# A change to a kernel

A Trainium2 kernel in raw Bass. Each change is traced through the code before it is run; then its result is given, and at the end why.

## The inputs

The reference program's inputs, by name, type and shape:

~~~text
L0_attn_x: float32 [8, 1024, 256]
L0_attn_w_attn: float32 [256, 768]
L0_attn_w_proj: float32 [256, 256]
L0_ffn_router_weight: float32 [64, 256]
L0_ffn_expert_bias: float32 [64]
L0_ffn_w1: float32 [64, 256, 128]
L0_ffn_w2: float32 [64, 128, 256]
L0_ffn_sw1: float32 [512, 256]
L0_ffn_sw2: float32 [256, 512]
L1_attn_W_qkv: float32 [256, 768]
L1_attn_b_qkv: float32 [768]
L1_attn_W_out: float32 [256, 256]
L1_attn_b_out: float32 [256]
L1_ffn_router_w: float32 [256, 8]
L1_ffn_router_bias: float32 []
L1_ffn_gate_w: float32 [8, 256, 128]
L1_ffn_up_w: float32 [8, 256, 128]
L1_ffn_down_w: float32 [8, 128, 256]
L1_ffn_s_gate_w: float32 [256, 512]
L1_ffn_s_up_w: float32 [256, 512]
L1_ffn_s_down_w: float32 [512, 256]
~~~

## The kernel

This version passes the check below. Parts that the changes do not touch are left out, as marked.

~~~python
import concourse.bass as bass
from concourse import mybir
from contextlib import ExitStack
fp32 = mybir.dt.float32
f32r = mybir.dt.float32r
bf16 = mybir.dt.bfloat16
u32 = mybir.dt.uint32
i32 = mybir.dt.int32
ALU = mybir.AluOpType
ACT = mybir.ActivationFunctionType
AX = mybir.AxisListType
B, T, C = 8, 1024, 256
N = B * T
NH, HD = 16, 16
P = 128
KC = C // P
BLK = 512
TPB = BLK // P
NBLK = N // BLK
GH = 4
NG = NH // GH
VW = HD + 1
# ... lines 23 to 26 left out
XW = C + E0
EPS = 1e-5
def take(eng, *pairs):
    for sem, n in pairs:
        eng.sem_inc(sem, -n)
class Phase:
    def __init__(self, nc, name):
        self.nc, self.name, self.ctx, self.sems = nc, name, ExitStack(), []
    def sb(self, name, shape, dt=fp32):
        return self.ctx.enter_context(self.nc.sbuf_tensor(f"{self.name}_{name}", shape, dt))
    def ps(self, name, shape, dt=fp32):
        return self.ctx.enter_context(self.nc.psum_tensor(f"{self.name}_{name}", shape, dt))
    def sem(self, name):
        self.sems.append(self.nc.alloc_semaphore(f"{self.name}_{name}"))
        return self.sems[-1]
    def __enter__(self):
        return self
    def __exit__(self, *a):
# ... lines 45 to 50 stand in the diff
        wh = ph.sb("wh", [P, KC, 3 * C], f32r)
        wl = ph.sb("wl", [P, KC, 3 * C], f32r)
        ident = ph.sb("ident", [P, P])
        mhalf = ph.sb("mhalf", [P, TPB])
        x = ph.sb("x", [P, 2, TPB, C])
        st = ph.sb("st", [P, TPB, 6])
        mv = ph.sb("mv", [P, TPB, 2])
# ... lines 58 to 92 stand in the diff
        v_v = v_d.rearrange("(b g j t p) c -> b j t p g c", b=B, g=NG, j=2, t=TPB, p=P)
        def rows(d):
            return d.rearrange("(b c p) (j t) -> b j p c t", b=B, p=P, j=2)
# ... lines 96 to 223 stand in the diff
    NPR = 4
    MBUF = 3
    SR = 4 * HD
# ... lines 227 to 242 left out
        consts = ph.sem("consts")
# ... lines 244 to 310 left out
                def load(g, j):
                    for name, dst, parts in (("qh", qs, (0, 1)), ("ql", qs, (2, 3)),
                                             ("kh", ks, (0, 2)), ("kl", ks, (1, 3))):
                        for r in parts:
                            e.dma_start(dst[r * HD:(r + 1) * HD, j].bitcast(fp32), src_rows[name][g]
                                        ).then_inc(stack_loaded[j], 16)
                    e.dma_start(vs[:, j], v_rows[g]).then_inc(stack_loaded[j], 16)
                    e.dma_start(maxima_row(j), zero[:]).then_inc(stack_loaded[j], 16)
# ... lines 319 to 522 left out
class Chain:
    def __init__(self, eng, sem):
        self.eng, self.sem, self.n = eng, sem, 0
    def __call__(self, ins):
        ins.then_inc(self.sem, 1)
        self.n += 1
        self.eng.wait_ge(self.sem, self.n)
    def settle(self):
        self(self.eng.drain())
    def close(self):
        if self.n:
            take(self.eng, (self.sem, self.n))
        self.n = 0
def identity(e, step, ident):
    step(e.memset(ident[:], 0.0))
    step(e.affine_select(out=ident[:], in_=ident[:], compare_op=ALU.not_equal, fill=1.0, base=0,
                         pattern=[[-1, ident.shape[0]]], channel_multiplier=1))
def split_weights(e, step, wf, wh, wl):
    step(e.tensor_copy(wh[:], wf[:]))
    step(e.tensor_tensor(wl[:], wf[:], wh[:].bitcast(fp32), ALU.subtract))
def parts3(ah, al, bh, bl):
    return ((ah, bh), (ah, bl), (al, bh))
def product(e, out, lhs, rhs, n_k, first=True, last=True, **kw):
    terms = [(a(k), b(k)) for k in range(n_k) for a, b in parts3(lhs[0], lhs[1], rhs[0], rhs[1])]
    for n, (a, b) in enumerate(terms):
        i = e.matmul(out, a, b, start=first and n == 0, stop=last and n == len(terms) - 1, **kw)
    return i
def variance(e, step, src, st, mv, ve, var_ready):
    for t in range(TPB):
        e.bn_stats(st[:, t], src[:, t])
    step.settle()
    for t in range(TPB):
        e.bn_aggr(mv[:, t], st[:, t])
    step.settle()
    e.tensor_scalar(ve[:], mv[:, :, 1], EPS, None, ALU.add).then_inc(var_ready, 1)
def scaling(e, mv, rs, nmr, rstd_ready, signal):
# ... lines 559 to 586 stand in the diff
        wf = ph.sb("wf", [P, KC, C + E])
        wh = ph.sb("wh", [P, KC, C + E], f32r)
        wl = ph.sb("wl", [P, KC, C + E], f32r)
        rbias = ph.sb("rbias", [P, NB])
        ident = ph.sb("ident", [P, P])
        mhalf = ph.sb("mhalf", [P, TPB])
# ... lines 593 to 599 left out
        st = ph.sb("st", [P, 2, TPB, 6])
        mv = ph.sb("mv", [P, 2, TPB, 2])
        ve = ph.sb("ve", [P, 2, TPB])
        rs = ph.sb("rs", [P, 2, TPB])
# ... lines 604 to 606 left out
        xn = ph.sb("xn", [P, 2, TPB, XW])
        xh = ph.sb("xh", [P, 2, KC, BLK], f32r)
        xl = ph.sb("xl", [P, 2, KC, BLK], f32r)
        sc = ph.sb("sc", [P, TPB, E])
        sb = ph.sb("sb", [P, TPB, E + 8 - K])
# ... lines 612 to 618 left out
        t_ps = ph.ps("t_ps", [P, KC, BLK])
# ... lines 620 to 630 left out
        w_loaded = ph.sem("w_loaded")
        pe_consts = ph.sem("pe_consts")
        pool_chain = ph.sem("pool_chain")
        dve_chain = ph.sem("dve_chain")
        o_loaded = [ph.sem(f"o_loaded{j}") for j in range(2)]
        x_loaded = [ph.sem(f"x_loaded{j}") for j in range(2)]
# ... lines 637 to 651 left out
        xn_ready = ph.sem("xn_ready")
        xn_turned = ph.sem("xn_turned")
        xh_ready = ph.sem("xh_ready")
        xl_ready = ph.sem("xl_ready")
# ... lines 656 to 672 left out
        with nc.Block() as block:
            @block.sync
            def _(e):
                def load_o(b, j):
# ... lines 677 to 686 stand in the diff
                        if layer == 0:
                            e.wait_ge(weights_ready, 1)
                            e.dma_start(tiles(xg_d[0:N])[d[0], d[1]], xn[:, d[1]]).then_inc(r_stored[d[1]], 16)
# ... lines 690 to 705 left out
                e.dma_start(rbias[:], rb_d.rearrange("(o n) -> o n", o=1).broadcast_to((P, NB))).then_inc(w_loaded, 16)
                if layer == 1:
                    e.dma_start(ybias[:], yb_d.rearrange("(o n) -> o n", o=1).broadcast_to((P, C))
                                ).then_inc(w_loaded, 16)
                for j in range(2):
# ... lines 711 to 728 stand in the diff
                identity(e, step, ident)
                step(e.memset(mhalf[:], -0.5))
                e.sem_inc(pe_consts, 1)
                step.close()
                def stages(a, b, c, d):
                    if c is not None:
                        e.wait_ge(xvar_ready, 1)
                        e.tensor_tensor(rs[:, 1], ve[:, 1], mhalf[:], ALU.pow).then_inc(xrstd_ready, 1)
                        take(e, (xvar_ready, 1))
                    if b is not None:
# ... lines 739 to 745 stand in the diff
                e.wait_ge(w_loaded, 48 if layer == 0 else 64)
                split_weights(e, step, wf, wh, wl)
# ... lines 748 to 812 left out
                def stages(a, b, c, d):
# ... lines 814 to 831 left out
                    if c is not None:
                        e.wait_ge(xh_ready, 1)
                        e.tensor_tensor(xl[:, c[1]], t_ps[:], xh[:, c[1]].bitcast(fp32), ALU.subtract
# ... lines 835 to 841 stand in the diff
                    e.sem_inc(x_stored[j], X_STORES)
                    e.sem_inc(r_stored[j], R_STORES)
                def stages(a, b, c, d):
# ... lines 845 to 874 left out
                    if c is not None:
                        e.wait_ge(xn_turned, 1)
                        e.activation(xh[:, c[1]], t_ps[:], ACT.Copy).then_inc(xh_ready, 1)
                        take(e, (xn_turned, 1))
                    if d is not None:
# ... lines 880 to 886 stand in the diff
            @block.tensor
            def _(e):
                e.wait_ge(pe_consts, 2)
# ... lines 890 to 896 left out
                def stages(a, b, c, d):
# ... lines 898 to 927 left out
                    if c is not None:
# ... lines 929 to 931 left out
                        take(e, (xn_ready, TPB))
                    if d is not None:
                        e.wait_ge(choice_ready, 1)
                        for t in range(TPB):
# ... lines 936 to 942 stand in the diff
    ROUNDS = CAP // 8
# ... lines 944 to 951 left out
        xh = ph.sb("xh", [P, 2, KC, BLK], f32r)
        xl = ph.sb("xl", [P, 2, KC, BLK], f32r)
# ... lines 954 to 964 left out
        ident = ph.sb("ident", [P, P])
# ... lines 966 to 968 left out
        w_loaded = ph.sem("w_loaded")
        w_split = ph.sem("w_split")
        pool_chain = ph.sem("pool_chain")
        dve_chain = ph.sem("dve_chain")
# ... lines 973 to 983 left out
        x_free = ph.sem("x_free")
# ... lines 985 to 990 left out
        stored = [ph.sem(f"stored{j}") for j in range(2)]
# ... lines 992 to 999 left out
                def load(b, j):
                    e.dma_start(xh[:, j].bitcast(fp32), turned(xh_d)[b, j]).then_inc(loaded[j], 16)
                    e.dma_start(xl[:, j].bitcast(fp32), turned(xl_d)[b, j]).then_inc(loaded[j], 16)
                def store(b, j):
                    e.wait_ge(out_ready, 1)
                    e.sem_inc(y_free, 1)
                    e.dma_start(acc0_v[b, j], out[:, j]).then_inc(stored[j], 16)
                    take(e, (out_ready, 1))
# ... lines 1008 to 1015 left out
                def blocks(first, last):
                    with e.Fori(first, last) as b:
                        reload(b, 0)
                        store(b - 1, 1)
                        reload(b, 1)
                        store(b, 0)
# ... lines 1022 to 1148 left out
def phase_experts(nc, slots, xg_d, w1_d, w2_d, acc0_d, acc1_d):
    PAIRS = E0 // 2
    SETS = 3
    NW = 2 * SETS
# ... lines 1153 to 1162 left out
        ident = ph.sb("ident", [P, P])
        t_ps = ph.ps("t_ps", [P, 2, BLK])
        h_ps = ph.ps("h_ps", [P, 2, BLK])
        y_ps = ph.ps("y_ps", [CAP, 2, BLK])
        pool_chain = ph.sem("pool_chain")
        ident_ready = ph.sem("ident_ready")
        w_loaded = [ph.sem(f"w_loaded{j}") for j in range(NW)]
# ... lines 1170 to 1172 left out
        xt_ready = ph.sem("xt_ready")
# ... lines 1174 to 1188 left out
                def load(expert, buf):
                    e.wait_ge(w_free, 1)
                    e.dma_start(w1[:, buf], w1_d.rearrange("e (k p) f -> e p k f", p=P)[expert]
                                ).then_inc(w_loaded[buf], 16)
                    e.dma_start(w2[:, buf], w2_d[expert]).then_inc(w_loaded[buf], 16)
                    take(e, (w_free, 1))
# ... lines 1195 to 1274 left out
def phase_linear_qkv(nc, x1_d, acc0_d, acc1_d, w_d, bqk_d, bv_d, x2_d, fq_d, fqh_d, fql_d, fkh_d, fkl_d, fkt_d, v_d):
    FE = 1e-4
    with Phase(nc, "lqk") as ph:
        wf = ph.sb("wf", [P, KC, 3 * C])
        wh = ph.sb("wh", [P, KC, 3 * C], f32r)
        wl = ph.sb("wl", [P, KC, 3 * C], f32r)
# ... lines 1281 to 1283 left out
        ident = ph.sb("ident", [P, P])
        mhalf = ph.sb("mhalf", [P, TPB])
# ... lines 1286 to 1290 left out
        st = ph.sb("st", [P, 2, TPB, 6])
        mv = ph.sb("mv", [P, 2, TPB, 2])
        ve = ph.sb("ve", [P, 2, TPB])
# ... lines 1294 to 1301 stand in the diff
        oh = ph.sb("oh", [P, 2, 4, BLK], f32r)
        ol = ph.sb("ol", [P, 2, 4, BLK], f32r)
        kt = ph.sb("kt", [P, 2, 2, TPB, P])
        vo = ph.sb("vo", [P, 2, TPB, NH, VW])
        t_ps = ph.ps("t_ps", [P, 2, BLK])
        qk = ph.ps("qk", [P, 4, BLK])
        vp = ph.ps("vp", [P, TPB, C])
        w_loaded = ph.sem("w_loaded")
        pe_consts = ph.sem("pe_consts")
        ones_ready = ph.sem("ones_ready")
        bias_ready = ph.sem("bias_ready")
        pool_chain = ph.sem("pool_chain")
        dve_chain = ph.sem("dve_chain")
        a_loaded = [ph.sem(f"a_loaded{j}") for j in range(2)]
        x_loaded = [ph.sem(f"x_loaded{j}") for j in range(2)]
# ... lines 1317 to 1325 left out
        xn_ready = ph.sem("xn_ready")
        xn_turned = ph.sem("xn_turned")
        xh_ready = ph.sem("xh_ready")
        xl_ready = ph.sem("xl_ready")
        qk_ready = ph.sem("qk_ready")
# ... lines 1331 to 1333 left out
        oh_ready = ph.sem("oh_ready")
        ol_ready = ph.sem("ol_ready")
# ... lines 1336 to 1338 left out
        v_ready = ph.sem("v_ready")
        vo_ready = ph.sem("vo_ready")
        x2_stored = [ph.sem(f"x2_stored{j}") for j in range(2)]
        stored = [ph.sem(f"stored{j}") for j in range(2)]
        STORES = 16 * (1 + 2 + 4 + 2)
# ... lines 1344 to 1348 left out
        v_v = v_d.rearrange("(b f j t p) c -> b j f p t c", b=B, f=2, j=2, t=TPB)
        with nc.Block() as block:
            @block.sync
            def _(e):
                def load(b, j):
                    e.dma_start(a0[:, j], tiles(acc0_d[0:N])[b, j]).then_inc(a_loaded[j], 16)
                    e.dma_start(a1[:, j], tiles(acc1_d[0:N])[b, j]).then_inc(a_loaded[j], 16)
                    e.dma_start(x1[:, j], tiles(x1_d)[b, j]).then_inc(x_loaded[j], 16)
                def stages(a, b, c):
                    if b is not None:
# ... lines 1359 to 1365 stand in the diff
                        j = c[1]
                        e.wait_ge(phi_ready, 4)
                        e.sem_inc(phi_relayed, 1)
                        e.dma_start(turned(fq_d)[c[0], j], phi[:, j, 0:2]).then_inc(stored[j], 16)
# ... lines 1370 to 1377 left out
                        for f in range(2):
                            e.dma_start(kt_v[c[0], j, f], kt[:, j, f]).then_inc(stored[j], 16)
                        take(e, (phi_ready, 4), (vo_ready, 1), (ol_ready, 4), (kt_ready, 1))
                e.dma_start(wf[:], w_d).then_inc(w_loaded, 16)
                e.dma_start(bqk[:], bqk_d).then_inc(w_loaded, 16)
# ... lines 1383 to 1389 stand in the diff
                identity(e, step, ident)
                step(e.memset(mhalf[:], -0.5))
                e.sem_inc(pe_consts, 1)
# ... lines 1393 to 1395 left out
                def stages(a, b, c):
                    if a is not None:
                        j = a[1]
                        e.wait_ge(a_loaded[j], 32)
                        e.tensor_tensor(a0[:, j], a0[:, j], a1[:, j], ALU.add).then_inc(sum_ready, 1)
                        take(e, (a_loaded[j], 32))
                    if b is not None:
                        e.wait_ge(xvar_ready, 1)
                        e.tensor_tensor(rs[:, 1], ve[:, 1], mhalf[:], ALU.pow).then_inc(xrstd_ready, 1)
                        take(e, (xvar_ready, 1))
                    if a is not None:
                        e.wait_ge(yvar_ready, 1)
                        e.tensor_tensor(rs[:, 0], ve[:, 0], mhalf[:], ALU.pow).then_inc(yrstd_ready, 1)
                        take(e, (yvar_ready, 1))
                    if c is not None:
                        j = c[1]
                        for k in range(4):
                            e.wait_ge(oh_ready, k + 1)
# ... lines 1414 to 1420 stand in the diff
                e.wait_ge(w_loaded, 48)
                step(e.tensor_scalar(wf[:, :, 0:C], wf[:, :, 0:C], HD ** -0.5, None, ALU.mult))
                step(e.tensor_scalar(bqk[:, 0:2], bqk[:, 0:2], HD ** -0.5, None, ALU.mult))
# ... lines 1424 to 1429 left out
                def stages(a, b, c):
# ... lines 1431 to 1446 left out
                    if c is not None:
# ... lines 1448 to 1454 left out
                        e.wait_ge(v_ready, 1)
                        e.tensor_tensor(vo[:, j, :, :, 0:HD], vp[:].rearrange("p t (h d) -> p t h d", d=HD),
                                        bv[:].rearrange("p (h d) -> p h d", d=HD).unsqueeze(1)
                                        .broadcast_to((P, TPB, NH, HD)), ALU.add).then_inc(vo_ready, 1)
# ... lines 1459 to 1468 stand in the diff
                for j in range(2):
                    e.sem_inc(x2_stored[j], 16)
                    e.sem_inc(stored[j], STORES)
# ... lines 1472 to 1479 left out
                def stages(a, b, c):
# ... lines 1481 to 1500 left out
                    if c is not None:
                        exponential(2)
                        high(c[1], 0)
                        exponential(3)
# ... lines 1505 to 1511 stand in the diff
                        high(c[1], 3)
                        e.wait_ge(k_turned, 1)
# ... lines 1514 to 1520 stand in the diff
            @block.tensor
            def _(e):
# ... lines 1523 to 1538 stand in the diff
                            e.wait_ge(xn_ready, t + 1)
                            for k in range(KC):
# ... lines 1541 to 1546 stand in the diff
                        e.wait_ge(phi_relayed, 1)
                        for f in range(2):
                            for t in range(TPB):
                                i = e.transpose(t_ps[:, f, t * P:(t + 1) * P],
# ... lines 1551 to 1557 stand in the diff
    with Phase(nc, "lin") as ph:
        qx = [ph.sb(f"qx{n}", [P, NBUF, F, T], f32r) for n in ("h", "l")]
        kk = [ph.sb(f"kk{n}", [P, NBUF, T], f32r) for n in ("h", "l")]
# ... lines 1561 to 1568 left out
        a_ps = ph.ps("a_ps", [P, 2, F // 2, P])
        b_ps = ph.ps("b_ps", [P, 2, F // 2, P])
        o_ps = ph.ps("o_ps", [P, 2, BLK])
        s_ps = ph.ps("s_ps", [P, F, VW])
        zeroed = ph.sem("zeroed")
        pool_chain = ph.sem("pool_chain")
        dve_chain = ph.sem("dve_chain")
        masks_ready = ph.sem("masks_ready")
        loaded = [ph.sem(f"loaded{j}") for j in range(NBUF)]
# ... lines 1578 to 1587 left out
        rows = {n: d.rearrange("(g p) t -> g p t", p=P) for n, d in
                (("fq", fq_d), ("fqh", fqh_d), ("fql", fql_d), ("fkh", fkh_d), ("fkl", fkl_d))}
        kt_rows = fkt_d.rearrange("(g k p) c -> g p k c", k=KB, p=P)
        v_rows = v_d.rearrange("(g k p) c -> g p k c", k=KB, p=P)
        o_rows = o_d.rearrange("(g s p) (h t) -> g h p s t", s=2, p=P, h=2)
# ... lines 1593 to 1603 stand in the diff
                    e.dma_start(kt[:, j], kt_rows[g]).then_inc(loaded[j], 16)
                    e.dma_start(vs[:, j], v_rows[g]).then_inc(loaded[j], 16)
                def outputs(g):
                    for h in range(2):
                        e.wait_ge(ot_ready, h + 1)
# ... lines 1609 to 1626 stand in the diff
                step(e.memset(own[:], 1.0))
                step(e.affine_select(out=own[:], in_=own[:], compare_op=ALU.is_ge, fill=0.0, base=0,
                                     pattern=[[-HD, F]], channel_multiplier=1))
# ... lines 1630 to 1638 stand in the diff
                for j in range(NBUF):
                    step(e.memset(qx[0][:, j].bitcast(fp32), 0.0))
                    e.sem_inc(zeroed, 1)
                e.wait_ge(masks_ready, 1)
                step.close()
                with e.Fori(0, G):
                    step(e.memset(state[:], 0.0))
# ... lines 1646 to 1707 left out
def phase_gated_ffn(nc, xh_d, xl_d, x3_d, wt_d, weights, out_d):
    NCH = E1 + SF1 // P
# ... lines 1710 to 1712 left out
        wh = [ph.sb(f"wh{n}", [P, KC, NCH * P], f32r) for n in ("g", "u", "d")]
        wl = [ph.sb(f"wl{n}", [P, KC, NCH * P], f32r) for n in ("g", "u", "d")]
        mhalf = ph.sb("mhalf", [P, TPB])
        xh = ph.sb("xh", [P, 2, KC, BLK], f32r)
        xl = ph.sb("xl", [P, 2, KC, BLK], f32r)
# ... lines 1718 to 1723 left out
        st = ph.sb("st", [P, TPB, 6])
        mv = ph.sb("mv", [P, TPB, 2])
        ve = ph.sb("ve", [P, TPB])
        rs = ph.sb("rs", [P, TPB])
# ... lines 1728 to 1735 left out
        dve_chain = ph.sem("dve_chain")
        pow_ready = ph.sem("pow_ready")
        x_loaded = [ph.sem(f"x_loaded{j}") for j in range(2)]
        w_loaded = [ph.sem(f"w_loaded{j}") for j in range(2)]
# ... lines 1740 to 1747 left out
        var_ready = ph.sem("var_ready")
        rstd_ready = ph.sem("rstd_ready")
# ... lines 1750 to 1752 left out
        stored = [ph.sem(f"stored{j}") for j in range(2)]
# ... lines 1754 to 1763 left out
                def load(b, j):
                    e.dma_start(xh[:, j].bitcast(fp32), turned(xh_d)[b, j]).then_inc(x_loaded[j], 16)
                    e.dma_start(xl[:, j].bitcast(fp32), turned(xl_d)[b, j]).then_inc(x_loaded[j], 16)
                    e.dma_start(wt[:, j], wt_rows[b, j].unsqueeze(0).broadcast_to((P, E1, BLK))
                                ).then_inc(w_loaded[j], 16)
                    e.dma_start(x3[:, j], tiles(x3_d)[b, j]).then_inc(w_loaded[j], 16)
                def store(b, j):
                    e.wait_ge(out_ready, 1)
                    e.dma_start(tiles(out_d)[b, j], yn[:, j]).then_inc(stored[j], 16)
                    take(e, (out_ready, 1))
# ... lines 1774 to 1922 left out
    rows = dram("expert_rows", N + DUMMY, XW)
# ... lines 1924 to 1985 left out
~~~

## The check

Each version is built for the chip and then run in the instruction-level simulator with its race detector on. The run must end, and the outputs must be finite and agree with the reference within bounds. A version can fail by a data race, a semaphore race, a deadlock, NaN or inf, wrong values, a read of memory that it has not written, or a refusal by the build. The simulator fills memory that was never written with NaN and refuses most reads of bytes that still belong to an earlier tile.

## Change 1, to the kernel above

~~~diff
--- before.py
+++ after.py
@@ -45,6 +45,19 @@
         self.nc.clear_and_free_semaphores(self.sems)
         self.nc.all_engine_barrier()
         return self.ctx.__exit__(*a)
+def pipeline(e, stages, depth, peeled=0):
+    start, last = depth // 2, 2 * B - 1
+    def blocks(n):
+        return [((n - s) // 2, (n - s) % 2) if 0 <= n - s <= last else None for s in range(depth)]
+    for n in range(2 * start):
+        stages(*blocks(n))
+    with e.Fori(start, B - peeled) as i:
+        for half in range(2):
+            stages(*((i - (s + 1 - half) // 2, (half - s) % 2) for s in range(depth)))
+    for n in range(2 * (B - peeled), last + depth):
+        stages(*blocks(n))
+def final(block):
+    return isinstance(block[0], int) and block[0] == B - 1
 def phase_qkv(nc, x_d, w_d, qh_d, ql_d, kh_d, kl_d, v_d):
     with Phase(nc, "qkv") as ph:
         wf = ph.sb("wf", [P, KC, 3 * C])
@@ -58,35 +71,34 @@
         ve = ph.sb("ve", [P, TPB])
         rs = ph.sb("rs", [P, TPB])
         xn = ph.sb("xn", [P, TPB, C])
-        xh = ph.sb("xh", [P, KC, BLK], f32r)
-        xl = ph.sb("xl", [P, KC, BLK], f32r)
+        xh = ph.sb("xh", [P, 2, KC, BLK], f32r)
+        xl = ph.sb("xl", [P, 2, KC, BLK], f32r)
         oh = ph.sb("oh", [P, 2, 4, BLK], f32r)
         ol = ph.sb("ol", [P, 2, 4, BLK], f32r)
         vo = ph.sb("vo", [P, 2, TPB, NH, VW])
-        tp = ph.ps("tp", [P, KC, BLK])
+        t_ps = ph.ps("t_ps", [P, KC, BLK])
         qk = ph.ps("qk", [P, 4, BLK])
-        vp = ph.ps("vp", [P, 2, 2, C])
+        vp = ph.ps("vp", [P, TPB, C])
         w_loaded = ph.sem("w_loaded")
-        w_chain = ph.sem("w_chain")
-        w_split = ph.sem("w_split")
-        consts = ph.sem("consts")
+        pe_consts = ph.sem("pe_consts")
+        ones_ready = ph.sem("ones_ready")
+        pool_chain = ph.sem("pool_chain")
+        dve_chain = ph.sem("dve_chain")
         x_loaded = [ph.sem(f"x_loaded{j}") for j in range(2)]
         x_free = ph.sem("x_free")
-        dve = ph.sem("dve")
         var_ready = ph.sem("var_ready")
         rstd_ready = ph.sem("rstd_ready")
         xn_ready = ph.sem("xn_ready")
-        xt_ready = ph.sem("xt_ready")
+        xn_turned = ph.sem("xn_turned")
         xh_ready = ph.sem("xh_ready")
-        xhl_ready = ph.sem("xhl_ready")
-        xhl_free = ph.sem("xhl_free")
+        xl_ready = ph.sem("xl_ready")
         qk_ready = ph.sem("qk_ready")
-        qkh_ready = ph.sem("qkh_ready")
-        qkl_ready = ph.sem("qkl_ready")
-        qk_free = ph.sem("qk_free")
+        oh_ready = ph.sem("oh_ready")
+        ol_ready = ph.sem("ol_ready")
         v_ready = ph.sem("v_ready")
-        v_out = ph.sem("v_out")
-        v_free = ph.sem("v_free")
+        vo_ready = ph.sem("vo_ready")
+        qk_read = ph.sem("qk_read")
+        v_read = ph.sem("v_read")
         stored = [ph.sem(f"stored{j}") for j in range(2)]
         STORES = 16 * (4 + TPB)
         x_v = x_d.rearrange("(b j t p) c -> b j p t c", j=2, t=TPB, p=P)
@@ -96,128 +108,131 @@
         with nc.Block() as block:
             @block.sync
             def _(e):
-                e.dma_start(wf[:], w_d).then_inc(w_loaded, 16)
                 def load(b, j):
                     e.dma_start(x[:, j], x_v[b, j]).then_inc(x_loaded[j], 16)
-                def store(b, j):
-                    for c in range(4):
-                        e.wait_ge(qkl_ready, c + 1)
-                        e.sem_inc(qk_free, 1)
-                    for d, s, c in ((qh_d, oh, 0), (kh_d, oh, 2), (ql_d, ol, 0), (kl_d, ol, 2)):
-                        e.dma_start(rows(d)[b, j], s[:, j, c:c + 2].bitcast(fp32)).then_inc(stored[j], 16)
-                    e.wait_ge(v_out, 2)
-                    e.sem_inc(v_free, 1)
-                    for t in range(TPB):
-                        e.dma_start(v_v[b, j, t], vo[:, j, t].rearrange("p (g h) d -> p g (h d)", g=NG)
-                                    ).then_inc(stored[j], 16)
-                    take(e, (qkl_ready, 4), (v_out, 2))
+                def stages(a, b):
+                    if a is not None and not final(a):
+                        e.wait_ge(x_free, 1)
+                        load(a[0] + 1, a[1])
+                        take(e, (x_free, 1))
+                    if b is not None:
+                        j = b[1]
+                        e.wait_ge(ol_ready, 4)
+                        for d, s, c in ((qh_d, oh, 0), (kh_d, oh, 2), (ql_d, ol, 0), (kl_d, ol, 2)):
+                            e.dma_start(rows(d)[b[0], j], s[:, j, c:c + 2].bitcast(fp32)).then_inc(stored[j], 16)
+                        e.sem_inc(qk_read, 1)
+                        e.wait_ge(vo_ready, 1)
+                        e.sem_inc(v_read, 1)
+                        for t in range(TPB):
+                            e.dma_start(v_v[b[0], j, t], vo[:, j, t].rearrange("p (g h) d -> p g (h d)", g=NG)
+                                        ).then_inc(stored[j], 16)
+                        take(e, (ol_ready, 4), (vo_ready, 1))
+                e.dma_start(wf[:], w_d).then_inc(w_loaded, 16)
                 for j in range(2):
                     load(0, j)
-                with e.Fori(0, B - 1) as b:
-                    for j in range(2):
-                        e.wait_ge(x_free, 1)
-                        load(b + 1, j)
-                        take(e, (x_free, 1))
-                        store(b, j)
-                for j in range(2):
-                    store(B - 1, j)
+                pipeline(e, stages, 2, peeled=1)
             @block.gpsimd
             def _(e):
-                e.memset(mhalf[:], -0.5)
-                e.memset(vo[:].rearrange("p j t h d -> p (j t h) d")[:, :, HD:VW], 1.0).then_inc(consts, 1)
-                e.memset(ident[:], 0.0).then_inc(consts, 1)
-                e.wait_ge(consts, 2)
-                e.affine_select(out=ident[:], in_=ident[:], compare_op=ALU.not_equal, fill=1.0, base=0,
-                                pattern=[[-1, P]], channel_multiplier=1).then_inc(w_split, 1)
-                with e.Fori(0, B):
-                    for j in range(2):
-                        e.wait_ge(var_ready, 1)
-                        e.tensor_tensor(rs[:], ve[:], mhalf[:], ALU.pow).then_inc(rstd_ready, 1)
-                        take(e, (var_ready, 1))
+                step = Chain(e, pool_chain)
+                identity(e, step, ident)
+                step(e.memset(mhalf[:], -0.5))
+                e.sem_inc(pe_consts, 1)
+                step(e.memset(vo[:].rearrange("p j t h d -> p (j t h) d")[:, :, HD:VW], 1.0))
+                e.sem_inc(ones_ready, 1)
+                step.close()
+                with e.Fori(0, 2 * B):
+                    e.wait_ge(var_ready, 1)
+                    e.tensor_tensor(rs[:], ve[:], mhalf[:], ALU.pow).then_inc(rstd_ready, 1)
+                    take(e, (var_ready, 1))
             @block.vector
             def _(e):
+                step = Chain(e, dve_chain)
                 e.wait_ge(w_loaded, 16)
-                e.tensor_scalar(wf[:, :, 0:C], wf[:, :, 0:C], HD ** -0.5, None, ALU.mult).then_inc(w_chain, 1)
-                e.wait_ge(w_chain, 1)
-                e.tensor_copy(wh[:], wf[:]).then_inc(w_chain, 1)
-                e.wait_ge(w_chain, 2)
-                e.tensor_tensor(wl[:], wf[:], wh[:].bitcast(fp32), ALU.subtract).then_inc(w_split, 1)
-                with e.Fori(0, B):
-                    for j in range(2):
+                step(e.tensor_scalar(wf[:, :, 0:C], wf[:, :, 0:C], HD ** -0.5, None, ALU.mult))
+                split_weights(e, step, wf, wh, wl)
+                e.sem_inc(pe_consts, 1)
+                step.close()
+                def stages(a, b):
+                    if a is not None:
+                        j = a[1]
                         e.wait_ge(x_loaded[j], 16)
-                        for t in range(TPB):
-                            e.bn_stats(st[:, t], x[:, j, t]).then_inc(dve, 1)
-                        for t in range(TPB):
-                            e.wait_ge(dve, t + 1)
-                            e.bn_aggr(mv[:, t], st[:, t]).then_inc(dve, 1)
-                        e.wait_ge(dve, 2 * TPB)
-                        e.tensor_scalar(ve[:], mv[:, :, 1], EPS, None, ALU.add).then_inc(var_ready, 1)
+                        variance(e, step, x[:, j], st, mv, ve, var_ready)
                         e.wait_ge(rstd_ready, 1)
                         for t in range(TPB):
                             e.tensor_scalar(xn[:, t], x[:, j, t], mv[:, t, 0:1], rs[:, t:t + 1],
                                             ALU.subtract, ALU.mult).then_inc(xn_ready, 1)
+                        take(e, (x_loaded[j], 16), (rstd_ready, 1))
+                    if b is not None:
+                        j = b[1]
+                        for c in range(4):
+                            e.wait_ge(oh_ready, c + 1)
+                            e.tensor_tensor(ol[:, j, c], qk[:, c], oh[:, j, c].bitcast(fp32),
+                                            ALU.subtract).then_inc(ol_ready, 1)
+                        take(e, (oh_ready, 4))
+                    if a is not None:
                         e.wait_ge(xh_ready, 1)
-                        e.sem_inc(x_free, 1)
-                        e.tensor_tensor(xl[:], tp[:], xh[:].bitcast(fp32), ALU.subtract).then_inc(xhl_ready, 1)
-                        for c in range(4):
-                            e.wait_ge(qkh_ready, c + 1)
-                            e.tensor_tensor(ol[:, j, c], qk[:, c], oh[:, j, c].bitcast(fp32),
-                                            ALU.subtract).then_inc(qkl_ready, 1)
-                        take(e, (dve, 2 * TPB), (rstd_ready, 1), (x_loaded[j], 16), (xh_ready, 1), (qkh_ready, 4))
+                        if not final(a):
+                            e.sem_inc(x_free, 1)
+                        e.tensor_tensor(xl[:, a[1]], t_ps[:], xh[:, a[1]].bitcast(fp32), ALU.subtract
+                                        ).then_inc(xl_ready, 1)
+                        take(e, (xh_ready, 1))
+                    step.close()
+                pipeline(e, stages, 2, peeled=1)
             @block.scalar
             def _(e):
-                e.sem_inc(stored[0], STORES)
-                e.sem_inc(stored[1], STORES)
-                e.sem_inc(xhl_free, 1)
-                e.wait_ge(consts, 1)
-                with e.Fori(0, B):
-                    for j in range(2):
-                        e.wait_ge(xt_ready, 1)
-                        e.wait_ge(xhl_free, 1)
-                        e.activation(xh[:], tp[:], ACT.Copy).then_inc(xh_ready, 1)
+                for j in range(2):
+                    e.sem_inc(stored[j], STORES)
+                e.wait_ge(ones_ready, 1)
+                def stages(a, b):
+                    if b is not None:
+                        j = b[1]
                         e.wait_ge(stored[j], STORES)
                         for c in range(4):
                             e.wait_ge(qk_ready, c + 1)
-                            e.activation(oh[:, j, c], qk[:, c], ACT.Copy).then_inc(qkh_ready, 1)
-                        for m in range(2):
-                            e.wait_ge(v_ready, m + 1)
-                            e.activation(vo[:, j, 2 * m:2 * m + 2, :, 0:HD],
-                                         vp[:, m].rearrange("p t (h d) -> p t h d", d=HD),
-                                         ACT.Copy).then_inc(v_out, 1)
-                        take(e, (xt_ready, 1), (xhl_free, 1), (stored[j], STORES), (qk_ready, 4), (v_ready, 2))
+                            e.activation(oh[:, j, c], qk[:, c], ACT.Copy).then_inc(oh_ready, 1)
+                    if a is not None:
+                        e.wait_ge(xn_turned, 1)
+                        e.activation(xh[:, a[1]], t_ps[:], ACT.Copy).then_inc(xh_ready, 1)
+                        take(e, (xn_turned, 1))
+                    if b is not None:
+                        e.wait_ge(v_ready, 1)
+                        e.activation(vo[:, j, :, :, 0:HD], vp[:].rearrange("p t (h d) -> p t h d", d=HD), ACT.Copy
+                                     ).then_inc(vo_ready, 1)
+                        take(e, (stored[j], STORES), (qk_ready, 4), (v_ready, 1))
+                pipeline(e, stages, 2)
                 for j in range(2):
                     e.wait_ge(stored[j], STORES)
             @block.tensor
             def _(e):
-                e.sem_inc(qk_free, 4)
-                e.sem_inc(v_free, 1)
-                e.wait_ge(w_split, 2)
-                with e.Fori(0, 2 * B):
-                    for t in range(TPB):
-                        e.wait_ge(xn_ready, t + 1)
-                        for k in range(KC):
-                            i = e.transpose(tp[:, k, t * P:(t + 1) * P], xn[:, t, k * P:(k + 1) * P], ident[:])
-                    i.then_inc(xt_ready, 1)
-                    e.wait_ge(xhl_ready, 1)
-                    for c in range(4):
-                        e.wait_ge(qk_free, c + 1)
-                        terms = [(wa, xa, k) for k in range(KC) for wa, xa in ((wh, xh), (wh, xl), (wl, xh))]
-                        for n, (wa, xa, k) in enumerate(terms):
-                            i = e.matmul(qk[:, c], wa[:, k, c * P:(c + 1) * P], xa[:, k],
-                                         start=n == 0, stop=n == len(terms) - 1)
-                        i.then_inc(qk_ready, 1)
-                    e.wait_ge(v_free, 1)
-                    for t in range(TPB):
-                        terms = [(xa, wa, k) for k in range(KC) for xa, wa in ((xh, wh), (xh, wl), (xl, wh))]
-                        for n, (xa, wa, k) in enumerate(terms):
-                            i = e.matmul(vp[:, t // 2, t % 2], xa[:, k, t * P:(t + 1) * P], wa[:, k, 2 * C:3 * C],
-                                         start=n == 0, stop=n == len(terms) - 1)
-                        if t == 1:
-                            i.then_inc(v_ready, 1)
-                        if t == TPB - 1:
-                            i.then_inc(xhl_free, 1)
-                            e.drain().then_inc(v_ready, 1)
-                    take(e, (xn_ready, TPB), (xhl_ready, 1), (qk_free, 4), (v_free, 1))
+                e.sem_inc(qk_read, 1)
+                e.sem_inc(v_read, 1)
+                e.wait_ge(pe_consts, 2)
+                def stages(a, b):
+                    if b is not None:
+                        j = b[1]
+                        e.wait_ge(xl_ready, 1)
+                        e.wait_ge(qk_read, 1)
+                        for c in range(4):
+                            cols = slice(c * P, (c + 1) * P)
+                            product(e, qk[:, c], (lambda k: wh[:, k, cols], lambda k: wl[:, k, cols]),
+                                    (lambda k: xh[:, j, k], lambda k: xl[:, j, k]), KC).then_inc(qk_ready, 1)
+                        take(e, (xl_ready, 1), (qk_read, 1))
+                    if a is not None:
+                        for t in range(TPB):
+                            e.wait_ge(xn_ready, t + 1)
+                            for k in range(KC):
+                                i = e.transpose(t_ps[:, k, t * P:(t + 1) * P], xn[:, t, k * P:(k + 1) * P], ident[:])
+                        i.then_inc(xn_turned, 1)
+                        take(e, (xn_ready, TPB))
+                    if b is not None:
+                        e.wait_ge(v_read, 1)
+                        for t in range(TPB):
+                            cols = slice(t * P, (t + 1) * P)
+                            i = product(e, vp[:, t], (lambda k: xh[:, j, k, cols], lambda k: xl[:, j, k, cols]),
+                                        (lambda k: wh[:, k, 2 * C:3 * C], lambda k: wl[:, k, 2 * C:3 * C]), KC)
+                        i.then_inc(v_ready, 1)
+                        take(e, (v_read, 1))
+                pipeline(e, stages, 2)
 def phase_softmax_attention(nc, qh_d, ql_d, kh_d, kl_d, v_d, o_d):
     G = B * NG
     NBUF = 3
@@ -559,28 +574,6 @@
     e.wait_ge(rstd_ready, 1)
     e.scalar_tensor_tensor(nmr[:], mv[:, :, 0], -1.0, rs[:], ALU.mult, ALU.mult).then_inc(signal, 1)
     take(e, (rstd_ready, 1))
-def pipeline(e, stages):
-    last = 2 * B - 1
-    def blocks(n):
-        return [((n - s) // 2, (n - s) % 2) if 0 <= n - s <= last else None for s in range(4)]
-    for n in (0, 1, 2, 3):
-        stages(*blocks(n))
-    with e.Fori(2, B) as i:
-        stages((i, 0), (i - 1, 1), (i - 1, 0), (i - 2, 1))
-        stages((i, 1), (i, 0), (i - 1, 1), (i - 1, 0))
-    for n in (last + 1, last + 2, last + 3):
-        stages(*blocks(n))
-def pipeline3(e, stages):
-    last = 2 * B - 1
-    def blocks(n):
-        return [((n - s) // 2, (n - s) % 2) if 0 <= n - s <= last else None for s in range(3)]
-    for n in (0, 1):
-        stages(*blocks(n))
-    with e.Fori(1, B - 1) as i:
-        stages((i, 0), (i - 1, 1), (i - 1, 0))
-        stages((i, 1), (i, 0), (i - 1, 1))
-    for n in range(last - 1, last + 3):
-        stages(*blocks(n))
 def phase_project_route(nc, layer, o_d, x_d, wp_d, rw_d, rb_d, yb_d, xo_d, xh_d, xl_d, xg_d, rt_d):
     E, K, NB = (E0, K0, E0) if layer == 0 else (E1, K1, 1)
     with Phase(nc, f"prj{layer}") as ph:
@@ -677,10 +670,10 @@
                     e.dma_start(o[:, j], o_rows[b, j]).then_inc(o_loaded[j], 16)
                 def load_x(b, j):
                     e.dma_start(x[:, j], tiles(x_d)[b, j]).then_inc(x_loaded[j], 16)
-                def stages(a, b, c, d, loads=True):
+                def stages(a, b, c, d):
                     if a is not None:
                         e.wait_ge(o_free, 1)
-                        if loads:
+                        if not final(a):
                             load_o(a[0] + 1, a[1])
                         take(e, (o_free, 1))
                     if d is not None:
@@ -711,18 +704,7 @@
                     load_o(0, j)
                 for j in range(2):
                     load_x(0, j)
-                stages((0, 0), None, None, None)
-                stages((0, 1), (0, 0), None, None)
-                stages((1, 0), (0, 1), (0, 0), None)
-                stages((1, 1), (1, 0), (0, 1), (0, 0))
-                with e.Fori(2, B - 1) as i:
-                    stages((i, 0), (i - 1, 1), (i - 1, 0), (i - 2, 1))
-                    stages((i, 1), (i, 0), (i - 1, 1), (i - 1, 0))
-                stages((B - 1, 0), (B - 2, 1), (B - 2, 0), (B - 3, 1), False)
-                stages((B - 1, 1), (B - 1, 0), (B - 2, 1), (B - 2, 0), False)
-                stages(None, (B - 1, 1), (B - 1, 0), (B - 2, 1))
-                stages(None, None, (B - 1, 1), (B - 1, 0))
-                stages(None, None, None, (B - 1, 1))
+                pipeline(e, stages, 4, peeled=1)
             @block.gpsimd
             def _(e):
                 step = Chain(e, pool_chain)
@@ -739,7 +721,7 @@
                         e.wait_ge(yvar_ready, 1)
                         e.tensor_tensor(rs[:, 0], ve[:, 0], mhalf[:], ALU.pow).then_inc(yrstd_ready, 1)
                         take(e, (yvar_ready, 1))
-                pipeline(e, stages)
+                pipeline(e, stages, 4)
             @block.vector
             def _(e):
                 step = Chain(e, dve_chain)
@@ -835,7 +817,7 @@
                                         ).then_inc(xl_ready, 1)
                         take(e, (xh_ready, 1))
                     step.close()
-                pipeline(e, stages)
+                pipeline(e, stages, 4)
             @block.scalar
             def _(e):
                 for j in range(2):
@@ -880,7 +862,7 @@
                         e.wait_ge(choice_turned, 1)
                         e.activation(rt[:, d[1]], r_ps[:], ACT.Copy).then_inc(rt_ready, 1)
                         take(e, (choice_turned, 1))
-                pipeline(e, stages)
+                pipeline(e, stages, 4)
                 for j in range(2):
                     e.wait_ge(x_stored[j], X_STORES)
                     e.wait_ge(r_stored[j], R_STORES)
@@ -936,7 +918,7 @@
                             i = e.transpose(r_ps[:, t * P:(t + 1) * P], mask[:, t], ident[:])
                         i.then_inc(choice_turned, 1)
                         take(e, (choice_ready, 1))
-                pipeline(e, stages)
+                pipeline(e, stages, 4)
 DUMMY = CAP
 def phase_shared_and_slots(nc, xh_d, xl_d, s1_d, s2_d, mt_d, acc0_d, acc1_d, xg_d, slots):
     HALF = N // 2
@@ -1294,8 +1276,8 @@
         rs = ph.sb("rs", [P, 2, TPB])
         nmr = ph.sb("nmr", [P, 2, TPB])
         xn = ph.sb("xn", [P, TPB, C])
-        xh = ph.sb("xh", [P, KC, BLK], f32r)
-        xl = ph.sb("xl", [P, KC, BLK], f32r)
+        xh = ph.sb("xh", [P, 2, KC, BLK], f32r)
+        xl = ph.sb("xl", [P, 2, KC, BLK], f32r)
         ex = ph.sb("ex", [P, 2, BLK])
         re = ph.sb("re", [P, 2, BLK])
         phi = ph.sb("phi", [P, 2, 4, BLK])
@@ -1359,7 +1341,7 @@
                         j = b[1]
                         e.wait_ge(inputs_used, 1)
                         e.dma_start(tiles(x2_d)[b[0], j], x2[:, j]).then_inc(x2_stored[j], 16)
-                        if not (isinstance(b[0], int) and b[0] == B - 1):
+                        if not final(b):
                             load(b[0] + 1, j)
                         take(e, (inputs_used, 1))
                     if c is not None:
@@ -1383,7 +1365,7 @@
                 e.dma_start(bv[:], bv_d.rearrange("(o n) -> o n", o=1).broadcast_to((P, C))).then_inc(w_loaded, 16)
                 for j in range(2):
                     load(0, j)
-                pipeline3(e, stages)
+                pipeline(e, stages, 3, peeled=1)
             @block.gpsimd
             def _(e):
                 step = Chain(e, pool_chain)
@@ -1414,7 +1396,7 @@
                             e.tensor_tensor(ol[:, j, k], phi[:, j, k], oh[:, j, k].bitcast(fp32), ALU.subtract
                                             ).then_inc(ol_ready, 1)
                         take(e, (oh_ready, 4))
-                pipeline3(e, stages)
+                pipeline(e, stages, 3)
             @block.vector
             def _(e):
                 step = Chain(e, dve_chain)
@@ -1459,10 +1441,11 @@
                         take(e, (exp_ready, 4), (v_ready, 1))
                     if b is not None:
                         e.wait_ge(xh_ready, 1)
-                        e.tensor_tensor(xl[:], t_ps[:], xh[:].bitcast(fp32), ALU.subtract).then_inc(xl_ready, 1)
+                        e.tensor_tensor(xl[:, b[1]], t_ps[:], xh[:, b[1]].bitcast(fp32), ALU.subtract
+                                        ).then_inc(xl_ready, 1)
                         take(e, (xh_ready, 1))
                     step.close()
-                pipeline3(e, stages)
+                pipeline(e, stages, 3)
             @block.scalar
             def _(e):
                 e.wait_ge(bias_ready, 1)
@@ -1505,7 +1488,7 @@
                         high(c[1], 1)
                     if b is not None:
                         e.wait_ge(xn_turned, 1)
-                        e.activation(xh[:], t_ps[:], ACT.Copy).then_inc(xh_ready, 1)
+                        e.activation(xh[:, b[1]], t_ps[:], ACT.Copy).then_inc(xh_ready, 1)
                         take(e, (xn_turned, 1))
                     if c is not None:
                         high(c[1], 2)
@@ -1514,7 +1497,7 @@
                         e.activation(kt[:, c[1]], t_ps[:].rearrange("p f (t c) -> p f t c", t=TPB), ACT.Copy
                                      ).then_inc(kt_ready, 1)
                         take(e, (qk_ready, 4), (phi_done, 4), (k_turned, 1))
-                pipeline3(e, stages)
+                pipeline(e, stages, 3)
                 for j in range(2):
                     e.wait_ge(x2_stored[j], 16)
                     e.wait_ge(stored[j], STORES)
@@ -1523,16 +1506,12 @@
                 e.wait_ge(pe_consts, 2)
                 def stages(a, b, c):
                     if c is not None:
+                        j = c[1]
                         e.wait_ge(xl_ready, 1)
                         for k in range(4):
                             cols = slice(k * P, (k + 1) * P)
                             product(e, qk[:, k], (lambda k: wh[:, k, cols], lambda k: wl[:, k, cols]),
-                                    (lambda k: xh[:, k], lambda k: xl[:, k]), KC).then_inc(qk_ready, 1)
-                        for t in range(TPB):
-                            cols = slice(t * P, (t + 1) * P)
-                            i = product(e, vp[:, t], (lambda k: xh[:, k, cols], lambda k: xl[:, k, cols]),
-                                        (lambda k: wh[:, k, 2 * C:3 * C], lambda k: wl[:, k, 2 * C:3 * C]), KC)
-                        i.then_inc(v_ready, 1)
+                                    (lambda k: xh[:, j, k], lambda k: xl[:, j, k]), KC).then_inc(qk_ready, 1)
                         take(e, (xl_ready, 1))
                     if b is not None:
                         for t in range(TPB):
@@ -1541,6 +1520,12 @@
                                 i = e.transpose(t_ps[:, k, t * P:(t + 1) * P], xn[:, t, k * P:(k + 1) * P], ident[:])
                         i.then_inc(xn_turned, 1)
                         take(e, (xn_ready, TPB))
+                    if c is not None:
+                        for t in range(TPB):
+                            cols = slice(t * P, (t + 1) * P)
+                            i = product(e, vp[:, t], (lambda k: xh[:, j, k, cols], lambda k: xl[:, j, k, cols]),
+                                        (lambda k: wh[:, k, 2 * C:3 * C], lambda k: wl[:, k, 2 * C:3 * C]), KC)
+                        i.then_inc(v_ready, 1)
                     if c is not None:
                         if b is not None:
                             e.wait_ge(xl_ready, 1)
@@ -1551,7 +1536,7 @@
                                                 phi[:, c[1], 2 + f, t * P:(t + 1) * P], ident[:])
                         i.then_inc(k_turned, 1)
                         take(e, (phi_relayed, 1))
-                pipeline3(e, stages)
+                pipeline(e, stages, 3)
 def phase_linear_attention(nc, fq_d, fqh_d, fql_d, fkh_d, fkl_d, fkt_d, v_d, o_d):
     G, F = 2 * B, 8
     NBUF = 2
@@ -1593,11 +1578,12 @@
         with nc.Block() as block:
             @block.sync
             def _(e):
-                def load(g, j):
+                def load_queries(g, j):
                     for dst, name in ((qx[0], "fqh"), (qx[1], "fql")):
                         for h in range(F):
                             e.dma_start(dst[h * HD:(h + 1) * HD, j, h].bitcast(fp32),
                                         rows[name][g, h * HD:(h + 1) * HD]).then_inc(loaded[j], 16)
+                def load(g, j):
                     e.dma_start(kk[0][:, j].bitcast(fp32), rows["fkh"][g]).then_inc(loaded[j], 16)
                     e.dma_start(kk[1][:, j].bitcast(fp32), rows["fkl"][g]).then_inc(loaded[j], 16)
                     e.dma_start(fq[:, j], rows["fq"][g]).then_inc(loaded[j], 16)
@@ -1609,18 +1595,24 @@
                         e.sem_inc(o_free, 1)
                         e.dma_start(o_rows[g, h], ot[:]).then_inc(ot_stored, 16)
                     take(e, (ot_ready, 2))
-                e.wait_ge(zeroed, 4)
+                load(0, 0)
                 for j in range(NBUF):
-                    load(j, j)
+                    e.wait_ge(zeroed, 2 * (j + 1))
+                    load_queries(j, j)
+                    if j + 1 < NBUF:
+                        load(j + 1, j + 1)
                 with e.Fori(0, G // NBUF - 1) as i:
                     for j in range(NBUF):
                         outputs(NBUF * i + j)
+                        load_queries(NBUF * i + j + NBUF, j)
                         load(NBUF * i + j + NBUF, j)
                 outputs(G - 2)
                 outputs(G - 1)
             @block.gpsimd
             def _(e):
                 step = Chain(e, pool_chain)
+                step(e.memset(qx[1][:, 0].bitcast(fp32), 0.0))
+                e.sem_inc(zeroed, 1)
                 step(e.memset(tri[:], 1.0))
                 step(e.affine_select(out=tri[:], in_=tri[:], compare_op=ALU.is_ge, fill=0.0, base=0,
                                      pattern=[[1, P]], channel_multiplier=-1))
@@ -1630,9 +1622,8 @@
                 step(e.affine_select(out=own[:], in_=own[:], compare_op=ALU.is_ge, fill=0.0, base=HD - 1,
                                      pattern=[[HD, F]], channel_multiplier=-1))
                 e.sem_inc(masks_ready, 1)
-                for j in range(NBUF):
-                    step(e.memset(qx[1][:, j].bitcast(fp32), 0.0))
-                    e.sem_inc(zeroed, 1)
+                step(e.memset(qx[1][:, 1].bitcast(fp32), 0.0))
+                e.sem_inc(zeroed, 1)
             @block.vector
             def _(e):
                 step = Chain(e, dve_chain)
~~~

### Trace

1. The hunks, in order.
- `pipeline(e, stages, depth, peeled=0)` and `final` arrive; the old `pipeline` and `pipeline3` go.
- qkv buffers: `xh`, `xl` gain a slot dimension; `tp` becomes `t_ps` (2 banks), `vp` becomes `[P, TPB, C]` (2 banks), `qk` keeps 4. Semaphores are renamed; `qk_read`, `v_read`, `vo_ready`, `ones_ready` are new.
- qkv bodies: all five engines become two-stage pipelines.
- prj: `loads` is replaced by `final(a)`, and the calls become depth 4.
- lqk: `xh`, `xl` gain a slot; the V products move after the transposes; depth 3.
- lin: `load` splits into `load_queries` and `load`; waits on `zeroed` become 2 then 4; the Pool memsets are reordered.

2. `pipeline` by hand, B=8, last=15.
- Depth 2: start=1, prologue n=0,1. At i=1, half 0: s=0 gives (1,0), s=1 gives (0,1). Half 1: (1,1),(1,0). With peeled=1 the loop runs i=1..6 and the tail n=14..16; with peeled=0, i=1..7 and n=16.
- Depth 3, half 0: (i,0),(i-1,1),(i-1,0); half 1: (i,1),(i,0),(i-1,1). The tail ends at 17.
- Depth 4, half 0: (i,0),(i-1,1),(i-1,0),(i-2,1), equal to the removed text. The tail ends at 18.
Every engine sees blocks 0 to 15 once per stage.

3. `final`. In qkv the sync and vector engines both use peeled=1, so n=14,15 carry the integer 7. Vector skips `e.sem_inc(x_free, 1)` there and sync skips the wait: 14 increments, 14 takes. In prj, `o_free` is still waited for and taken in every stage; only the load is skipped. In lqk the tail's n=14 has b=(6,1), which loads block (7,1); n=15 and 16 have b[0]=7 and skip. The counts agree.

4. qkv, `t_ps` and `xn`. May the transposes of block n overwrite `t_ps` while block n-1 is being read? The tensor engine first does `e.wait_ge(xl_ready, 1)` for block n-1. That follows vector's read, which itself waited on `xh_ready`, hence on the scalar read. `xn` for block n is written after vector's wait on `xh_ready` in the stage before, which implies `xn_turned`. Both close.

5. qkv, `xh[:, j]` slots. The scalar engine writes slot n%2 after `xn_turned` of block n. The V products of block n-2, the last readers of that slot, precede those transposes on the tensor queue, and the Trainium skill's TensorE page says matmuls start and complete in program order. The write is therefore ordered. The same rule makes `i.then_inc(v_ready, 1)` on the last product cover all of `vp`, although the old `drain` is gone.

6. qkv, `qk` and `vp` reuse. `qk_read` starts at 1, and sync adds 1 after `ol_ready` reaches 4, when both readers of `qk` are done. `v_read` starts at 1 and grows after `vo_ready`. `qk_ready` may reach 8 if block n's products start before the scalar engine's `take` of 4, but the next wait comes after that take, and one engine supplies the increments in order. Each `qk[:, c]` is one whole bank, so scalar and vector reads of different c do not meet; the same c is ordered by `oh_ready`. Pairs of `vp[:, t]` share a bank, but their groups run one after another, and a later start flag clears bits, not data.

7. qkv deadlock? In stage n the tensor engine does qk(n-1), transposes(n), V(n-1). Vector produces `xn`(n) before `ol`(n-1); scalar produces `oh`(n-1), `xh`(n), `vo`(n-1). Sync waits for `x_free`(n), which needs `xh_ready`(n), and only then stores n-1. None of those needs sync's stage n; `qk_read` for n-1 came from stage n-1. No cycle. `stored[j]`: eight DMAs of 16 make 128 = `STORES`.

8. qkv constants and operands. `wh`, `wl` and `ident` are complete before `pe_consts` reaches 2, its total of one increment from each of two engines. The ones column precedes `ones_ready`, which scalar waits on before it signals `vo_ready`. Inside `variance`, `settle` drains before each dependent read. The `xl` subtraction has one PSUM and one SBUF input, which is legal. The extra SBUF is 8 KiB per partition, a small growth.

9. lqk reordering. Does vector's `e.wait_ge(v_ready, 1)` before `xl` deadlock with the later V products? The tensor order is qk(c), transposes(b), V(c), then `e.wait_ge(xl_ready, 1)`; V comes before that wait, so vector gets `v_ready`. Transposes(b) now precede V and need `xn_ready`. The lines that make `xn` are left out; the printed part of vector after `v_ready` holds only `vo` and `xl`, so nothing printed puts `xn` behind `v_ready`. The `xh` slots follow step 5, with b and c on opposite parities. Rewriting `vp` in the next stage follows `xl_ready` of that stage's c, raised after vector's `vo` read. No fault shows.

10. lin loads. `load(0, 0)` before any wait writes `kk`, `fq`, `kt` and `vs`; the memsets touch `qx`, so starting it early is harmless on the printed lines. `loaded[j]` receives the same total as before.

11. lin, the semaphore `zeroed`. Pool does `step(e.memset(qx[1][:, 0]...))` and `e.sem_inc(zeroed, 1)`, then the masks, then slot 1 and a second increment. Vector does:
`for j in range(NBUF): step(e.memset(qx[0][:, j].bitcast(fp32), 0.0)); e.sem_inc(zeroed, 1)`.
So `zeroed` gets two increments from each of two engines, four in all. Sync waits `e.wait_ge(zeroed, 2 * (j + 1))`: for j=0 the threshold is 2. Is 2 reachable only by Pool's first and vector's first? No. Vector's two increments alone make 2, and no instruction orders vector's second increment after Pool's first: vector waits for `masks_ready` only after its loop.

12. Consequence. If vector supplies both, sync issues `load_queries(0, 0)`, whose `fql` DMAs write `qx[1][h * HD:(h + 1) * HD, 0, h]` while Pool's memset of `qx[1][:, 0]` may still run. The old wait for 4 could be met only by all four increments. The threshold 4 for j=1 is still unambiguous. With equal-sized memsets, the usual timing has one increment from each engine, so the values may well be right; the wait is nevertheless satisfiable by different increments on a program-order reading.

13. Weighing. The qkv, prj and lqk changes close on the printed lines. The one fault is `wait_ge(zeroed, 2)` in the linear-attention phase. It is primarily a semaphore race, with a possible data race on `qx[1][:, 0]` behind it. The ambiguity exists whatever the timing, so the forecast is a semaphore race reported at that wait.

Verdict before the run: it fails with a semaphore race (chance of passing: 7 in 100).

### Result

The version failed with a semaphore race.

~~~text
SemaphoreRace: Pool (I-8171) increments semaphore 100:lin_zeroed from 2 to 3 and is not ordered after SP (I-7942)'s wait for it >= 2, which can be met by DVE (I-8176) (incremented it to 2) and also by this update: on hardware the wait may pass after either.
~~~

## Trying a fix

Step 11 found it: SP (I-7942) waits for 2 on `lin_zeroed`, DVE (I-8176) made 2, and the unordered Pool (I-8171) made 3. The message names no slot. Each slot needs its own semaphore, whose total of 2 takes one increment from each engine.

~~~diff
--- before.py
+++ after.py
@@ -1556,5 +1556,5 @@
         o_ps = ph.ps("o_ps", [P, 2, BLK])
         s_ps = ph.ps("s_ps", [P, F, VW])
-        zeroed = ph.sem("zeroed")
+        zeroed = [ph.sem(f"zeroed{j}") for j in range(NBUF)]
         pool_chain = ph.sem("pool_chain")
         dve_chain = ph.sem("dve_chain")
@@ -1598,5 +1598,5 @@
                 load(0, 0)
                 for j in range(NBUF):
-                    e.wait_ge(zeroed, 2 * (j + 1))
+                    e.wait_ge(zeroed[j], 2)
                     load_queries(j, j)
                     if j + 1 < NBUF:
@@ -1613,5 +1613,5 @@
                 step = Chain(e, pool_chain)
                 step(e.memset(qx[1][:, 0].bitcast(fp32), 0.0))
-                e.sem_inc(zeroed, 1)
+                e.sem_inc(zeroed[0], 1)
                 step(e.memset(tri[:], 1.0))
                 step(e.affine_select(out=tri[:], in_=tri[:], compare_op=ALU.is_ge, fill=0.0, base=0,
@@ -1624,5 +1624,5 @@
                 e.sem_inc(masks_ready, 1)
                 step(e.memset(qx[1][:, 1].bitcast(fp32), 0.0))
-                e.sem_inc(zeroed, 1)
+                e.sem_inc(zeroed[1], 1)
             @block.vector
             def _(e):
@@ -1630,5 +1630,5 @@
                 for j in range(NBUF):
                     step(e.memset(qx[0][:, j].bitcast(fp32), 0.0))
-                    e.sem_inc(zeroed, 1)
+                    e.sem_inc(zeroed[j], 1)
                 e.wait_ge(masks_ready, 1)
                 step.close()
~~~

Each wait for 2 now needs both increments its semaphore ever gets, and each follows a completed memset of that slot, so the query loads are ordered behind both memsets. The early loads and the split stay. One more semaphore is allocated. The remaining risks are a left-out use of `zeroed` and a second fault that the first one hid; the printed lines show neither, so a pass is likely. Chance of passing: 88 in 100.

The patched version passed the check.

The run confirms the five edits together on `zeroed`; none was run alone, and the patched version was not run on a chip. It cures the fault: each slot's wait needs Pool's and the vector engine's clear of that slot. The try's "needs" is too strict: by the rule below, one semaphore per engine, each waited for to `j + 1`, would also do; that was not run. Neither of the forecast's open risks, a left-out use of `zeroed` and a second fault, showed in the run. The printed lines show no other place to mend.

## Why change 1 failed

The message names the missing order after the wait. The rule for increments of 1 each, as here, is this: for a wait for at least a count, an increment it did not count must be ordered after the wait or after the increments it counted. The old threshold of 4 needed all four, so none was left over. A chip can be harmed, by the code: a wait met by one engine's pair may let the other's clear erase loaded queries. That schedule was not run.

The trace in hindsight. Step 11 decided it: "Vector's two increments alone make 2", and "no instruction orders vector's second increment after Pool's first". The mirror case, Pool's two increments alone, went unmentioned; the message does not tell which of Pool's increments it reports. Step 12's doubt about timing fits the message, which reports the semaphore and not an overlap on `qx`. One side remark is false: step 1 says that all five qkv engines become two-stage pipelines, but Pool runs a plain loop, `with e.Fori(0, 2 * B):`, and only the other four call `pipeline`; the forecast does not rest on it. Step 9 rested partly on left-out lines that make `xn`, and step 10 on printed lines only. The patched version differs from the failing one only in `zeroed`, so the simulator accepts the pipelines, the added `xh` and `xl` slots and the early `load(0, 0)`.

To carry over. When a wait for all increments of a semaphore fed by two engines is split into smaller thresholds, check for each threshold that every increment it is not meant to count is ordered after the wait or after the increments it counts. Here one engine's own two could reach the threshold; a separate semaphore per slot, with one increment from each engine and a wait for both, avoids it.
